# Transformer layer: differential attention, top-6 expert routing, expert MLPs, normalisation

A Trainium2 kernel in raw Bass, and a series of changes to it. Each change is traced through the code, then its result is given.

The kernel runs four stages in order: `project` forms rotated q and k, and v, `attend` does differential attention and routing, `experts` runs the expert products, and `finish` normalises the result. In `attend` every engine but Pool, which goes tile by tile, walks the same turns, 32 per batch, in the modes "first", "steady" and "last", and each step lags the scores by a constant such as `OUT` or `SLOT`. For each tile of 128 tokens the vector engine picks the top six experts and compares them into `hit`. Pool sums `hit` into `mask`, multiplies `hit` by the positions into `hit_pos`, and scatters slot entries from the reduced `pos_k`. Counting semaphores such as `hit_step`, `hit_pos_done` and `pos_k_done` order the engines, and most waits name a count that must stand for a given tile or turn.

## The inputs

The reference program's inputs, by name, type and shape:

~~~text
L0_attn_x: float32 [8, 1024, 512]
L0_attn_wq: float32 [512, 512]
L0_attn_wk: float32 [512, 512]
L0_attn_wv: float32 [512, 512]
L0_attn_wout: float32 [512, 512]
L0_attn_lambda_q1: float32 [64]
L0_attn_lambda_q2: float32 [64]
L0_attn_lambda_k1: float32 [64]
L0_attn_lambda_k2: float32 [64]
L0_attn_subln_weight: float32 [128]
L0_ffn_gate_w: float32 [64, 512]
L0_ffn_w1: float32 [64, 352, 512]
L0_ffn_w2: float32 [64, 512, 352]
L0_ffn_w3: float32 [64, 352, 512]
L0_ffn_sw1: float32 [704, 512]
L0_ffn_sw2: float32 [512, 704]
L0_ffn_sw3: float32 [704, 512]
~~~

## The kernel

This version passes the check below. Parts that the changes do not touch are left out, as marked.

~~~python
from contextlib import ExitStack
import numpy as np
import concourse.bass as bass
from concourse import mybir
F32 = mybir.dt.float32
F32R = mybir.dt.float32r
BF16 = mybir.dt.bfloat16
I32 = mybir.dt.int32
U32 = mybir.dt.uint32
ALU = mybir.AluOpType
ACT = mybir.ActivationFunctionType
AX = mybir.AxisListType
P = 128
BATCH, SEQ, DIM = 8, 1024, 512
TOKENS = BATCH * SEQ
KD = DIM // P
HALF = 64
SUBS = DIM // HALF
HEADS = SUBS // 2
VD = 2 * HALF
FREQ = HALF // 2
GROUP = P // FREQ
LAMBDA_INIT = 0.8 - 0.6 * float(np.exp(-0.3 * 12))
SCALE = 1.0 / (128**-0.5)
EPS = 1e-5
EXPERTS, TOPK, CAP, INTER = 64, 6, 128, 352
SHARED = 704
CHUNK = 512
DMA = 16
class Stage:
    def __init__(self, nc, name):
        self.nc, self.name, self.stack = nc, name, ExitStack()
    def __enter__(self):
        return self
    def __exit__(self, *error):
        return self.stack.__exit__(*error)
    def sbuf(self, name, shape, dt=F32):
        return self.stack.enter_context(self.nc.sbuf_tensor(f"{self.name}_{name}", shape, dt))
    def psum(self, name, shape, dt=F32):
        return self.stack.enter_context(self.nc.psum_tensor(f"{self.name}_{name}", shape, dt))
    def sem(self, name):
        return self.stack.enter_context(self.nc.semaphore(f"{self.name}_{name}"))
def split_product(nc, out, lhs, rhs, first, last):
    nc.tensor.matmul(out, lhs[0], rhs[0], start=first, stop=False)
    nc.tensor.matmul(out, lhs[0], rhs[1], start=False, stop=False)
    return nc.tensor.matmul(out, lhs[1], rhs[0], start=False, stop=last)
def project(nc, x_t, w_qk, w_v, rope_plain, rope_cross, q_parts, k_parts, v_parts):
    x_view = x_t.rearrange("(k p) t -> p k t", p=P)
    with Stage(nc, "proj") as st:
# ... lines 50 to 83 left out
        PAIRS = 2 * SUBS // GROUP
        VT = CHUNK // P
        chunks = 2 * BATCH
        with nc.Block() as block:
# ... lines 88 to 152 left out
            def _(dve):
# ... lines 154 to 161 left out
                def qk_low(c, m):
                    dve.wait_ge(hi_done, PAIRS * c + m + 1)
                    nc.vector.tensor_tensor(out_lo[m % 2][:], turned[m % 2][:], out_hi[m % 2][:].bitcast(F32), ALU.subtract).then_inc(lo_done, 1)
                def v_low(c, m):
                    dve.wait_ge(v_hi_done, VT * c + m + 1)
                    nc.vector.tensor_tensor(v_out[m % 2][:, :, 1, :], ps_v[m % 2][:], v_out[m % 2][:, :, 0, :].bitcast(F32), ALU.subtract).then_inc(v_lo_done, 1)
                with dve.Fori(0, BATCH) as b:
                    for half in range(2):
# ... lines 170 to 172 left out
                        for m in range(PAIRS):
# ... lines 174 to 177 left out
                            for src, table, dst, sem in ((0, plain, by_real, real_done), (1, cross, by_imag, imag_done)):
                                nc.vector.tensor_tensor(
                                    dst[i][:],
                                    ps_qk[i][:, src : src + 1, :].to_broadcast([P, 2, CHUNK]),
                                    table[m // 2][:, :, cols],
                                    ALU.mult,
                                ).then_inc(sem if src == 0 else qk_read, 1)
                            dve.wait_ge(real_done, n + 1)
                            dve.wait_ge(qk_read, n + 3)
                            nc.vector.tensor_tensor(turned[i][:], by_real[i][:], by_imag[i][:], ALU.add).then_inc(turned_done, 1)
                            if m:
                                qk_low(c, m - 1)
# ... lines 190 to 217 left out
                            for k in range(KD):
                                last = split_product(
                                    nc, ps_v[m % 2][:],
                                    (x_hi[half][:, k, toks], x_lo[half][:, k, toks]),
                                    (wv[0][:, k, :], wv[1][:, k, :]),
                                    k == 0, k == KD - 1)
                            last.then_inc(v_done, 1)
def attend(nc, q_parts, k_parts, v_parts, x, lambdas, subln, w_out, gate_t, ident_in, before_in, empty_slots, x1, x1_parts, total, slots):
    TILES = SEQ // P
    QT = 4
    QUADS = 2 * HEADS
    STEPS = QUADS * QT
    DIFF, TURN, LOW, VALUE, BACK, SQUARE, OUT, GATE, ROUTE, PLACE, SLOT = 1, 2, 3, 6, 9, 10, 24, 28, 30, 32, 34
    VALUE_TILES = [(0, 1, 2, 3), (4, 5, 6), (7,)]
    HALF_TILES = TILES // 2
    LOADS_QK = 8
    BIG = 1.0e6
    with Stage(nc, "att") as st:
        q_buf = [st.sbuf(f"q{i}", [P, 2, CHUNK], F32R) for i in range(2)]
        k_buf = [st.sbuf(f"k{i}", [P, 2, SEQ], F32R) for i in range(2)]
        v_buf = [st.sbuf(f"v{i}", [P, TILES, 2 * VD], F32R) for i in range(2)]
        prob = [[st.sbuf(f"prob{s}{i}", [P, SEQ]) for i in range(2)] for s in range(2)]
        diff = [st.sbuf(f"diff{i}", [P, SEQ]) for i in range(2)]
        diff_hi = [st.sbuf(f"diff_hi{i}", [P, TILES, CHUNK], F32R) for i in range(2)]
        diff_lo = [st.sbuf(f"diff_lo{i}", [P, TILES, CHUNK], F32R) for i in range(2)]
# ... lines 243 to 271 left out
        iota_i = st.sbuf("iota_i", [P, EXPERTS], I32)
        iota = st.sbuf("iota", [P, EXPERTS])
        token_i = st.sbuf("token_i", [P, 1], I32)
        token = st.sbuf("token", [P, 1])
# ... lines 276 to 280 left out
        x_in = [st.sbuf(f"x_in{i}", [P, DIM]) for i in range(2)]
        summed = st.sbuf("summed", [P, DIM])
        stats = st.sbuf("stats", [P, 6])
        mean_var = st.sbuf("mean_var", [P, 2])
        var_eps = st.sbuf("var_eps", [P, 1])
        neg_mean = st.sbuf("neg_mean", [P, 1])
# ... lines 287 to 294 left out
        top_val = st.sbuf("top_val", [P, 8])
        top_idx = st.sbuf("top_idx", [P, 8], U32)
        chosen = [st.sbuf(f"chosen{i}", [P, TOPK]) for i in range(2)]
        hit = st.sbuf("hit", [P, TOPK, EXPERTS])
        hit3 = st.sbuf("hit3", [P, TOPK // 2, EXPERTS])
        hit2 = st.sbuf("hit2", [P, EXPERTS])
        mask = st.sbuf("mask", [P, EXPERTS], BF16)
        mask_seen = st.sbuf("mask_seen", [P, EXPERTS], BF16)
        pos = st.sbuf("pos", [P, EXPERTS])
        hit_pos = st.sbuf("hit_pos", [P, TOPK, EXPERTS])
        pos_k = st.sbuf("pos_k", [P, TOPK])
        over = st.sbuf("over", [P, TOPK])
        first_slot = st.sbuf("first_slot", [P, TOPK])
        slot_f = st.sbuf("slot_f", [P, TOPK])
        slot_sum = st.sbuf("slot_sum", [P, TOPK])
        slot = [st.sbuf(f"slot{i}", [P, TOPK], I32) for i in range(QT)]
        entry = [st.sbuf(f"entry{i}", [P, TOPK, 2]) for i in range(QT)]
        ps_s = [st.psum(f"ps_s{s}", [P, SEQ]) for s in range(2)]
        ps_t = st.psum("ps_t", [P, TILES, P])
        ps_o = st.psum("ps_o", [P, CHUNK])
        ps_m = st.psum("ps_m", [P, 512])
        POS = slice(P, P + EXPERTS)
        weights_in, lam_loaded, consts_in, pads_out = (st.sem(n) for n in ("weights_in", "lam_loaded", "consts_in", "pads_out"))
        held = st.sem("held")
        before_done = st.sem("before_done")
        weight_step = st.sem("weight_step")
# ... lines 321 to 342 left out
        SETUP_POOL, SETUP_DVE = 6, 8
        ROUTE_STEPS, HIT_STEPS, SLOT_STEPS, RMS_STEPS, LN_STEPS = 4, 3, 4, 4, 3
        SCATTER = DMA * TOPK
        TILES_ALL = TOKENS // P
        def turns(mode):
            return range(SLOT - QT + 1 if mode == "last" else STEPS)
        def live(mode, jl, lag):
            return jl >= lag if mode == "first" else jl < lag if mode == "last" else True
        def quad(b, jl, lag):
            return QUADS * b + (jl - lag) // QT, (jl - lag) // QT % QUADS
        def tile(b, jl, lag):
            at = (jl - lag) // QT
            return TILES * b + at, at % TILES, TILES // 2 * b + at // 2
        def wait_past(eng, sem, value):
            if not isinstance(value, int) or value > 0:
                eng.wait_ge(sem, value)
        def load_qk(sp, b, q):
            th, h, i = q // HEADS, q % HEADS, q % 2
            own = slice(th * CHUNK, th * CHUNK + CHUNK)
            for s in range(2):
                src = slice((2 * h + s) * FREQ, (2 * h + s + 1) * FREQ)
                for ri in range(2):
                    at = s * HALF + ri * FREQ
                    sp.dma_start(q_buf[i][at : at + FREQ].bitcast(F32), q_parts[b, :, ri, src, own].rearrange("l f t -> f l t")).then_inc(qk_in[i], DMA)
                    sp.dma_start(k_buf[i][at : at + FREQ].bitcast(F32), k_parts[b, :, ri, src, :].rearrange("l f t -> f l t")).then_inc(qk_in[i], DMA)
        def load_v(sp, b, q):
            sp.dma_start(v_buf[q % 2][:].bitcast(F32), v_parts[b, q % HEADS].rearrange("(t p) c -> p t c", p=P)).then_inc(v_in[q % 2], DMA)
        def sp_turns(sp, b, mode):
            for jl in turns(mode):
# ... lines 372 to 388 left out
                if live(mode, jl, OUT):
                    n, k, pair = tile(b, jl, OUT)
                    if t == 0:
                        wait_past(sp, sum_done, n - 1)
                        sp.sem_inc(held, 1)
                        sp.dma_start(x_in[k % 2][:], x[bass.ds(n * P, P), :]).then_inc(x_loaded[k % 2], DMA)
# ... lines 395 to 399 left out
        def pe_turns(pe, b, mode):
            for jl in turns(mode):
# ... lines 402 to 434 left out
                if i < len(VALUE_TILES) and live(mode, jl, VALUE):
                    qn, q = quad(b, jl, VALUE)
                    if i == 0:
                        pe.wait_ge(hi_done, QT * (qn + 1))
                        pe.wait_ge(lo_done, QT * (qn + 1))
                        pe.wait_ge(lo2_done, QT * (qn + 1))
                        pe.wait_ge(v_in[q % 2], DMA * (QUADS // 2 * b + (jl - VALUE) // QT // 2 + 1))
                        wait_past(pe, raw_done, qn)
                    for c in VALUE_TILES[i]:
# ... lines 444 to 465 left out
        def pe_turn_heads(pe, b, jl):
            n, _, _ = tile(b, jl, OUT)
            pe.wait_ge(normed_done, n + 1)
            wait_past(pe, score_done, n)
            for h in range(HEADS):
                last = nc.tensor.transpose(ps_m[:, h * P : h * P + P], normed[:, h, :], ident[:])
            last.then_inc(at_done, 1)
        def pe_product(pe, b, jl):
            n, _, _ = tile(b, jl, OUT)
            pe.wait_ge(weight_step, 3)
            pe.wait_ge(at_lo_done, n + 1)
            for e in range(KD):
                last = split_product(nc, ps_m[:], (heads_t[0][:, e, :], heads_t[1][:, e, :]), (wo[0][:, e, :], wo[1][:, e, :]), e == 0, e == KD - 1)
            last.then_inc(y_done, 1)
        def pe_turn_x1(pe, b, jl):
            n, k, _ = tile(b, jl, OUT)
            pe.wait_ge(sum_done, n + 1)
            pe.wait_ge(x1_done, n + 1)
            for c in range(KD):
                last = nc.tensor.transpose(ps_m[:, c * P : c * P + P], x1_buf[k % 2][:, c * P : c * P + P], ident[:])
            last.then_inc(xt_done, 1)
        def pe_gate(pe, b, jl, mode):
            n, _, _ = tile(b, jl, GATE)
            if live(mode, jl, PLACE):
# ... lines 490 to 496 left out
                nc.tensor.matmul(ps_m[:, POS], ones[:], mask_seen[:], start=False, stop=True).then_inc(pos_done, 1)
            if live(mode, jl, GATE):
                pe.wait_ge(xt_lo_done, n + 1)
                for c in range(KD):
                    last = split_product(nc, ps_m[:, 0:EXPERTS], (x1_t[:, 0, c, :], x1_t[:, 1, c, :]), (gate[0][:, c, :], gate[1][:, c, :]), c == 0, c == KD - 1)
                last.then_inc(gate_done, 1)
        def act_turns(act, b, mode):
            for jl in turns(mode):
                piece = jl % QT
                n, k, pair = tile(b, jl, OUT)
                if piece == BACK % QT and live(mode, jl, BACK):
                    qn, _ = quad(b, jl, BACK)
                    act.wait_ge(value_done, qn + 1)
                    wait_past(act, back_done, qn)
                    nc.scalar.copy(out_t[:], ps_o[:]).then_inc(out_t_done, 1)
                if live(mode, jl, LOW):
                    _, q = quad(b, jl, LOW)
                    t = (jl - LOW) % QT
                    act.wait_ge(rest_done, STEPS * b + jl - LOW + 1)
                    nc.scalar.copy(diff_lo[q % 2][:, HALF_TILES:, t * P : t * P + P], ps_t[:, HALF_TILES:, :]).then_inc(lo2_done, 1)
                if mode == "first" and jl == QUADS:
# ... lines 518 to 520 left out
                if live(mode, jl, 0):
                    for s in range(2):
                        exp(act, b, jl, s)
                if piece == 0 and live(mode, jl, GATE):
                    act.wait_ge(lmax_done, n)
                    wait_past(act, route_step, ROUTE_STEPS * (n - 1))
                    nc.scalar.activation(score_exp[:], ps_m[:, 0:EXPERTS], ACT.Exp, bias=logit_max[:], accum_out=score_sum[:]).then_inc(score_done, 1)
                if piece == 3 and live(mode, jl, OUT):
                    act.wait_ge(xt_done, n + 1)
                    wait_past(act, gate_done, n)
                    wait_past(act, parts_stored, DMA * n)
                    nc.scalar.copy(x1_t[:, 0], ps_m[:].rearrange("p (h t) -> p h t", t=P)).then_inc(xt_hi_done, 1)
                if live(mode, jl, TURN):
                    qn, q = quad(b, jl, TURN)
                    t = (jl - TURN) % QT
                    act.wait_ge(t_done, STEPS * b + jl - TURN + 1)
                    wait_past(act, value_done, qn - 1)
                    nc.scalar.copy(diff_hi[q % 2][:, :, t * P : t * P + P], ps_t[:]).then_inc(hi_done, 1)
                if piece == BACK % QT and live(mode, jl, BACK):
                    _, q = quad(b, jl, BACK)
                    act.wait_ge(back_done, quad(b, jl, BACK)[0] + 1)
                    nc.scalar.copy(raw[:, q // HEADS, :, q % HEADS, :], ps_o[:].rearrange("p (t d) -> p t d", d=VD)).then_inc(raw_done, 1)
                if live(mode, jl, SQUARE):
                    qn, q = quad(b, jl, SQUARE)
                    h, par, t = q % HEADS, q // HEADS, (jl - SQUARE) % QT
                    act.wait_ge(raw_done, qn + 1)
                    wait_past(act, square_done, STEPS * b + jl - SQUARE)
                    nc.scalar.activation(square_junk[:], raw[:, par, t, h, :], ACT.Square, scale=VD**-0.5, accum_out=squares[:, par, t, h : h + 1]).then_inc(square_done, 1)
                if piece == 2 and live(mode, jl, OUT):
                    act.wait_ge(ln_done, n + 1)
                    wait_past(act, x1_stored[k % 2], 2 * DMA * pair)
                    wait_past(act, xt_done, n - 1)
                    nc.scalar.activation(x1_buf[k % 2][:], summed[:], ACT.Identity, bias=shift[:], scale=rstd[:]).then_inc(x1_done, 1)
                if piece == 0 and live(mode, jl, OUT):
                    act.wait_ge(at_done, n + 1)
                    wait_past(act, y_done, n)
                    nc.scalar.copy(heads_t[0][:], ps_m[:].rearrange("p (h t) -> p h t", t=P)).then_inc(at_hi_done, 1)
        def exp(act, b, jl, s):
            j, i = STEPS * b + jl, jl % 2
            act.wait_ge(max_done[s], j + 1)
            wait_past(act, diff_done, j - 1)
            if s == 0:
                q, t = jl // QT, jl % QT
                wait_past(act, normed_done, TILES * (b - 1) + QT * (q // HEADS) + t + 1)
                total = mass0[:, q // HEADS, t, q % HEADS : q % HEADS + 1]
            else:
                total = mass1[:, i : i + 1]
            nc.scalar.activation(prob[s][i][:], ps_s[s][:], ACT.Exp, bias=neg_max[:, s, i : i + 1], accum_out=total).then_inc(exp_done[s], 1)
        def dve_turns(dve, b, mode):
            for jl in turns(mode):
                piece = jl % QT
                n, k, pair = tile(b, jl, OUT)
                if live(mode, jl, LOW):
                    _, q = quad(b, jl, LOW)
                    t = (jl - LOW) % QT
                    own = (slice(None), slice(0, HALF_TILES), slice(t * P, t * P + P))
                    dve.wait_ge(hi_done, STEPS * b + jl - LOW + 1)
                    nc.vector.tensor_tensor(diff_lo[q % 2][own], ps_t[:, 0:HALF_TILES, :], diff_hi[q % 2][own].bitcast(F32), ALU.subtract).then_inc(lo_done, 1)
                if piece == 1 and live(mode, jl, OUT):
                    dve.wait_ge(at_hi_done, n + 1)
                    nc.vector.tensor_tensor(heads_t[1][:], ps_m[:].rearrange("p (h t) -> p h t", t=P), heads_t[0][:].bitcast(F32), ALU.subtract).then_inc(at_lo_done, 1)
                if live(mode, jl, DIFF):
                    i = (jl - DIFF) % 2
                    j = STEPS * b + jl - DIFF
                    q1, t1 = (jl - DIFF) // QT % QUADS, (jl - DIFF) % QT
                    dve.wait_ge(exp_done[1], j + 1)
                    nc.vector.reciprocal(mass1_inv[:, i : i + 1], mass1[:, i : i + 1]).then_inc(inv_done, 1)
                if piece == 2 and live(mode, jl, ROUTE):
                    dve_route(dve, b, jl, 0)
                if live(mode, jl, 0):
                    row_max(dve, b, jl, 0)
                if piece == 2 and live(mode, jl, ROUTE):
                    dve_route(dve, b, jl, 1)
                if live(mode, jl, 0):
                    row_max(dve, b, jl, 1)
                if piece == 0 and live(mode, jl, PLACE):
                    read_positions(dve, tile(b, jl, PLACE)[0], live(mode, jl, GATE))
                if piece == 0 and live(mode, jl, GATE):
                    dve.wait_ge(gate_done, n)
                    nc.vector.tensor_reduce(logit_max[:], ps_m[:, 0:EXPERTS], AX.X, ALU.max, negate=True).then_inc(lmax_done, 1)
                if live(mode, jl, DIFF):
                    dve.wait_ge(inv_done, j + 1)
                    nc.vector.scalar_tensor_tensor(weight2[:, i : i + 1], mass1_inv[:, i : i + 1], mass0[:, q1 // HEADS, t1, q1 % HEADS : q1 % HEADS + 1], neg_lam[:], ALU.mult, ALU.mult).then_inc(weight_done, 1)
                if piece == 2 and live(mode, jl, ROUTE):
                    dve_route(dve, b, jl, 2)
                if live(mode, jl, DIFF):
                    dve.wait_ge(weight_done, j + 1)
                    wait_past(dve, t_done, j - 1)
                    nc.vector.scalar_tensor_tensor(diff[i][:], prob[1][i][:], weight2[:, i : i + 1], prob[0][i][:], ALU.mult, ALU.add).then_inc(diff_done, 1)
                if piece == 1 and live(mode, jl, OUT):
                    dve.wait_ge(y_done, n + 1)
                    dve.wait_ge(x_loaded[k % 2], DMA * (pair + 1))
                    wait_past(dve, x1_done, n)
                    nc.vector.tensor_tensor(summed[:], ps_m[:], x_in[k % 2][:], ALU.add).then_inc(sum_done, 1)
                    dve.wait_ge(sum_done, n + 1)
                    nc.vector.bn_stats(stats[:], summed[:]).then_inc(stats_done, 1)
                    dve.wait_ge(stats_done, n + 1)
                    wait_past(dve, ln_done, n)
                    dve.sem_inc(held, 1)
                    nc.vector.bn_aggr(mean_var[:], stats[:]).then_inc(mv_done, 1)
                if piece == 2 and live(mode, jl, SLOT):
                    r = tile(b, jl, SLOT)[0]
                    dve.wait_ge(hit_pos_done, r + 1)
                    nc.vector.tensor_reduce(pos_k[:], hit_pos[:], AX.X, ALU.add).then_inc(pos_k_done, 1)
                if piece == 3 and live(mode, jl, OUT):
                    dve.wait_ge(xt_hi_done, n + 1)
                    nc.vector.tensor_tensor(x1_t[:, 1], ps_m[:].rearrange("p (h t) -> p h t", t=P), x1_t[:, 0].bitcast(F32), ALU.subtract).then_inc(xt_lo_done, 1)
        def dve_route(dve, b, jl, place):
            r, k, _ = tile(b, jl, ROUTE)
            done = ROUTE_STEPS * r
            if place == 0:
                dve.wait_ge(score_done, r + 1)
                nc.vector.reciprocal(score_inv[:], score_sum[:]).then_inc(route_step, 1)
                wait_past(dve, chosen_done, r)
                dve.sem_inc(held, 1)
                nc.vector.max(top_val[:], score_exp[:]).then_inc(route_step, 1)
            if place == 1:
                dve.wait_ge(route_step, done + 2)
                dve.sem_inc(held, 1)
                nc.vector.max_index(top_idx[:], top_val[:], score_exp[:]).then_inc(route_step, 1)
                dve.wait_ge(entry_free, r + 1)
                nc.vector.tensor_scalar(entry[k % QT][:, :, 1], top_val[:, 0:TOPK], score_inv[:], None, ALU.mult).then_inc(route_step, 1)
            if place == 2:
                dve.wait_ge(route_step, done + 3)
                wait_past(dve, hit_pos_done, r)
                nc.vector.tensor_tensor(
                    hit[:], iota[:].unsqueeze(1).to_broadcast([P, TOPK, EXPERTS]),
                    top_idx[:, 0:TOPK].unsqueeze(2).to_broadcast([P, TOPK, EXPERTS]), ALU.is_equal).then_inc(hit_step, 1)
        def read_positions(dve, n, gated):
            dve.wait_ge(pos_done, n + 1)
            if gated:
                dve.wait_ge(gate_done, n + 2)
            nc.vector.tensor_copy(pos[:], ps_m[:, POS]).then_inc(pos_read, 1)
            nc.vector.tensor_tensor(mask_seen[:], mask_seen[:], mask[:], ALU.add).then_inc(seen_done, 1)
        def row_max(dve, b, jl, s):
            i = jl % 2
            dve.wait_ge(s_done[s], STEPS * b + jl + 1)
            nc.vector.tensor_reduce(neg_max[:, s, i : i + 1], ps_s[s][:], AX.X, ALU.max, negate=True).then_inc(max_done[s], 1)
        def pool_norm(pool, n, par, t, j):
            pool.wait_ge(exp_done[0], j + 1)
            nc.gpsimd.tensor_tensor(mass_squared[:], mass0[:, par, t, :], mass0[:, par, t, :], ALU.mult).then_inc(rms_step, 1)
            pool.wait_ge(rms_step, RMS_STEPS * n + 1)
            nc.gpsimd.tensor_tensor(eps_mass[:], mass_squared[:], eps_col[:], ALU.mult).then_inc(rms_step, 1)
            pool.wait_ge(rms_step, RMS_STEPS * n + 2)
            pool.wait_ge(square_done, j + 1)
            nc.gpsimd.tensor_tensor(rms_sum[:], squares[:, par, t, :], eps_mass[:], ALU.add).then_inc(rms_step, 1)
            pool.wait_ge(rms_step, RMS_STEPS * n + 3)
            nc.gpsimd.tensor_tensor(rms[:], rms_sum[:], pow_col[:], ALU.pow).then_inc(rms_step, 1)
            pool.wait_ge(rms_step, RMS_STEPS * n + 4)
            wait_past(pool, at_done, n)
            nc.gpsimd.tensor_tensor(normed[:], raw[:, par, t, :, :], rms[:].unsqueeze(2).to_broadcast([P, HEADS, VD]), ALU.mult).then_inc(normed_done, 1)
        def pool_tiles(pool, b, final):
            for k in range(TILES):
                n = TILES * b + k
                early = n if isinstance(b, int) else TILES
                pool.wait_ge(mv_done, n + 1)
                wait_past(pool, x1_done, n)
                nc.gpsimd.tensor_tensor(var_eps[:], mean_var[:, 1:2], eps_col[:, 0:1], ALU.add).then_inc(ln_step, 1)
                nc.gpsimd.tensor_tensor(neg_mean[:], zeros[:, 0:1], mean_var[:, 0:1], ALU.subtract).then_inc(ln_step, 1)
                pool.wait_ge(ln_step, LN_STEPS * n + 2)
                nc.gpsimd.tensor_tensor(rstd[:], var_eps[:], pow_col[:, 0:1], ALU.pow).then_inc(ln_step, 1)
                pool.wait_ge(ln_step, LN_STEPS * n + 3)
                nc.gpsimd.tensor_tensor(shift[:], neg_mean[:], rstd[:], ALU.mult).then_inc(ln_done, 1)
                if early >= QT:
                    pool.wait_ge(scattered[k % QT], SCATTER * (2 * b + (k - QT) // QT + 1))
                    pool.sem_inc(entry_free, 1)
                if early >= 1:
                    pool_choose(pool, n - 1, (k - 1) % 2)
                if k < TILES - 1:
                    par, t = (k + 1) // QT, (k + 1) % QT
                    pool_norm(pool, n + 1, par, t, STEPS * b + QT * HEADS * par + QT * (HEADS - 1) + t)
                elif not final:
                    pool_norm(pool, n + 1, 0, 0, STEPS * (b + 1) + QT * (HEADS - 1))
                if early >= 2:
                    pool_scatter(pool, n - 2, k - 2)
                if early >= 1:
                    pool_hit_pos(pool, n - 1)
        def pool_hit_pos(pool, n):
            pool.wait_ge(pos_read, n + 1)
            pool.wait_ge(hit_step, HIT_STEPS * (n + 1))
            wait_past(pool, pos_k_done, n)
            nc.gpsimd.tensor_tensor(hit_pos[:], hit[:], pos[:].unsqueeze(1).to_broadcast([P, TOPK, EXPERTS]), ALU.mult).then_inc(hit_pos_done, 1)
        def pool_choose(pool, n, par):
            pool.wait_ge(route_step, ROUTE_STEPS * n + 3)
            pool.sem_inc(held, 1)
            nc.gpsimd.tensor_copy(chosen[par][:], top_idx[:, 0:TOPK]).then_inc(chosen_done, 1)
            pool.wait_ge(hit_step, HIT_STEPS * n + 1)
            nc.gpsimd.tensor_tensor(hit3[:], hit[:, 0 : TOPK // 2, :], hit[:, TOPK // 2 :, :], ALU.add).then_inc(hit_step, 1)
            pool.wait_ge(hit_step, HIT_STEPS * n + 2)
            nc.gpsimd.tensor_tensor(hit2[:], hit3[:, 0, :], hit3[:, 1, :], ALU.add).then_inc(hit_step, 1)
            pool.wait_ge(hit_step, HIT_STEPS * n + 3)
            pool.wait_ge(seen_done, n + 1)
            nc.gpsimd.tensor_tensor(mask[:], hit2[:], hit3[:, 2, :], ALU.add).then_inc(mask_done, 1)
        def pool_scatter(pool, n, at):
            par, four = at % 2, at % QT
            done = SLOT_STEPS * n
            pool.wait_ge(chosen_done, n + 1)
            pool.wait_ge(pos_k_done, n + 1)
            pool.sem_inc(held, 1)
            nc.gpsimd.tensor_scalar(over[:], pos_k[:], float(CAP), BIG, ALU.is_ge, ALU.mult).then_inc(slot_step, 1)
            nc.gpsimd.tensor_scalar(first_slot[:], chosen[par][:], float(CAP), None, ALU.mult).then_inc(slot_step, 1)
            nc.gpsimd.tensor_copy(entry[four][:, :, 0], token[:].to_broadcast([P, TOPK])).then_inc(token_done, 1)
            pool.wait_ge(slot_step, done + 2)
            nc.gpsimd.tensor_tensor(slot_f[:], first_slot[:], pos_k[:], ALU.add).then_inc(slot_step, 1)
            pool.wait_ge(token_done, 2 * n + 1)
            pool.sem_inc(held, 1)
            nc.gpsimd.tensor_scalar(token[:], token[:], float(P), None, ALU.add).then_inc(token_done, 1)
            pool.wait_ge(slot_step, done + 3)
            nc.gpsimd.tensor_tensor(slot_sum[:], slot_f[:], over[:], ALU.add).then_inc(slot_step, 1)
            pool.wait_ge(slot_step, done + 4)
            pool.sem_inc(held, 1)
            nc.gpsimd.tensor_copy(slot[four][:], slot_sum[:]).then_inc(slot_done, 1)
            pool.wait_ge(route_step, ROUTE_STEPS * (n + 1))
            pool.wait_ge(token_done, 2 * n + 2)
            pool.wait_ge(slot_done, n + 1)
            pool.sem_inc(held, 1)
            for c in range(TOPK):
                nc.gpsimd.indirect_dma_start(
                    slots, bass.IndirectOffsetOnAxis(ap=slot[four][:, c : c + 1], axis=0), entry[four][:, c, :], None,
                    bounds_check=EXPERTS * CAP - 1, oob_is_err=False,
                ).then_inc(scattered[four], DMA)
        with nc.Block() as block:
# ... lines 743 to 767 left out
            def _(pe):
                pe.wait_ge(consts_in, 2 * DMA)
                pe.wait_ge(before_done, 2)
                pe.wait_ge(setup_dve, SETUP_DVE)
                pe_turns(pe, 0, "first")
                with pe.Fori(1, BATCH) as b:
                    pe_turns(pe, b, "steady")
                pe_turns(pe, BATCH, "last")
            @block.scalar
            def _(act):
                act.wait_ge(setup_dve, 2)
                nc.scalar.activation(lam_exp[:], lam_sum[:], ACT.Exp).then_inc(setup_act, 1)
                act_turns(act, 0, "first")
                with act.Fori(1, BATCH) as b:
                    act_turns(act, b, "steady")
                act_turns(act, BATCH, "last")
            @block.vector
            def _(dve):
# ... lines 786 to 791 left out
                dve.wait_ge(setup_dve, 1)
                nc.vector.tensor_reduce(lam_sum[:], lam_prod[:], AX.X, ALU.add).then_inc(setup_dve, 1)
                nc.vector.memset(ones[:], 1.0).then_inc(setup_dve, 1)
                nc.vector.memset(mask_seen[:], 0.0).then_inc(setup_dve, 1)
                dve.wait_ge(setup_pool, SETUP_POOL)
                nc.vector.tensor_copy(iota[:], iota_i[:]).then_inc(setup_dve, 1)
                nc.vector.tensor_copy(token[:], token_i[:]).then_inc(setup_dve, 1)
                dve.wait_ge(setup_act, 1)
# ... lines 800 to 804 left out
                with dve.Fori(1, BATCH) as b:
                    dve_turns(dve, b, "steady")
                dve_turns(dve, BATCH, "last")
            @block.gpsimd
            def _(pool):
                pool.sem_inc(entry_free, QT)
                nc.gpsimd.memset(zeros[:], 0.0).then_inc(setup_pool, 1)
                nc.gpsimd.memset(pow_col[:], -0.5).then_inc(setup_pool, 1)
                nc.gpsimd.memset(eps_col[:], EPS).then_inc(setup_pool, 1)
                nc.gpsimd.iota(iota_i[:], [[1, EXPERTS]], base=0, channel_multiplier=0).then_inc(setup_pool, 1)
                nc.gpsimd.iota(token_i[:], [[0, 1]], base=0, channel_multiplier=1).then_inc(setup_pool, 1)
                nc.gpsimd.memset(square_junk[:], 0.0).then_inc(setup_pool, 1)
                pool.wait_ge(setup_pool, SETUP_POOL)
                pool.wait_ge(pads_out, 3 * DMA)
                pool.wait_ge(weights_in, 3 * DMA)
                pool.wait_ge(setup_dve, SETUP_DVE)
                nc.gpsimd.tensor_tensor(wo_raw[:], wo_raw[:], subln_col[:].unsqueeze(2).to_broadcast([P, KD, DIM]), ALU.mult).then_inc(weight_step, 1)
                pool.wait_ge(setup_act, 3)
                nc.gpsimd.tensor_tensor(wo[1][:], wo_raw[:], wo[0][:].bitcast(F32), ALU.subtract).then_inc(weight_step, 1)
                nc.gpsimd.tensor_tensor(gate[1][:], gate_raw[:], gate[0][:].bitcast(F32), ALU.subtract).then_inc(weight_step, 1)
                pool_norm(pool, 0, 0, 0, QT * (HEADS - 1))
                pool_tiles(pool, 0, False)
                with pool.Fori(1, BATCH - 1) as b:
                    pool_tiles(pool, b, False)
                pool_tiles(pool, BATCH - 1, True)
                pool_choose(pool, TILES_ALL - 1, (TILES_ALL - 1) % 2)
                pool_scatter(pool, TILES_ALL - 2, TILES_ALL - 2)
                pool_hit_pos(pool, TILES_ALL - 1)
                pool_scatter(pool, TILES_ALL - 1, TILES_ALL - 1)
def experts(nc, x1, x1_parts, slots, w13_t, w2_t, sw13_t, sw2_t, ident_in, total):
    FULL = SHARED // P
    REST = SHARED - FULL * P
    UNITS = FULL + 1
    GROUPS = TOKENS // CHUNK
    PER = EXPERTS // GROUPS
    TT = CHUNK // P
    HT = -(-INTER // P)
    LAST = INTER - (HT - 1) * P
    assert REST == HALF
    with Stage(nc, "exp") as st:
# ... lines 845 to 870 left out
        const_in, table_in, shared_in = st.sem("const_in"), st.sem("table_in"), st.sem("shared_in")
        held = st.sem("held")
        split_hi, split_lo = st.sem("split_hi"), st.sem("split_lo")
        table_t, table_done = st.sem("table_t"), st.sem("table_done")
# ... lines 875 to 888 left out
        PLAN = [["0:", 0, 1], [2, 3, 4], [5, "z0", "z1"], ["z2", "z3:", "z3"]]
        def load_x(sp, g):
            sp.dma_start(
                x_t[:].rearrange("p t l c w -> p t (l c w)").bitcast(F32),
                x1_parts[bass.ds(g * TT, TT)].rearrange("t p w -> p t w")).then_inc(xt_in, DMA)
        def load_w13(sp, e):
            sp.dma_start(w13_raw[:], w13_t[e].rearrange("(k p) n -> p k n", p=P)).then_inc(w13_in, DMA)
        def load_w2(sp, e):
            sp.dma_start(w2_raw[:, 0 : HT - 1, :], w2_t[e, 0 : (HT - 1) * P, :].rearrange("(k p) n -> p k n", p=P)).then_inc(w2_in, DMA)
            sp.dma_start(w2_raw[0:LAST, HT - 1, :], w2_t[e, (HT - 1) * P : INTER, :]).then_inc(w2_in, DMA)
        def w13_high(act, e):
            act.wait_ge(w13_in, DMA * (e + 1))
            nc.scalar.copy(w13[0][:], w13_raw[:]).then_inc(w13_hi_done, 1)
        def w2_high(act, e):
            act.wait_ge(w2_in, 2 * DMA * (e + 1))
            nc.scalar.copy(w2[0][:, 0 : HT - 1, :], w2_raw[:, 0 : HT - 1, :])
            nc.scalar.copy(w2[0][0:LAST, HT - 1, :], w2_raw[0:LAST, HT - 1, :]).then_inc(w2_hi_done, 1)
        def w13_low(dve, e):
            dve.wait_ge(w13_hi_done, e + 1)
            nc.vector.tensor_tensor(w13[1][:], w13_raw[:], w13[0][:].bitcast(F32), ALU.subtract).then_inc(w13_lo_done, 1)
        def w2_low(dve, e):
            dve.wait_ge(w2_hi_done, e + 1)
            full, rest = (slice(0, P), slice(0, HT - 1)), (slice(0, LAST), HT - 1)
            nc.vector.tensor_tensor(w2[1][full], w2_raw[full], w2[0][full].bitcast(F32), ALU.subtract)
            nc.vector.tensor_tensor(w2[1][rest], w2_raw[rest], w2[0][rest].bitcast(F32), ALU.subtract).then_inc(w2_lo_done, 1)
# ... lines 914 to 1013 left out
        def act_unit(act, g, u):
            if isinstance(u, int):
                n = UNITS * g + u
                w = P if u < FULL else REST
                act.wait_ge(up_done, n + 1 + UNITS)
                act.wait_ge(hid_done, n + 1)
                nc.scalar.activation(silu[u % 2][0:w, :], ps_ab[u % 2][0:w, 0, :], ACT.Silu).then_inc(silu_done, 1)
                act.wait_ge(hid_done, n + 3)
                if u == 0:
                    act.wait_ge(z_done, TT * (g + 1))
                nc.scalar.copy(hid_hi[0:w, u, :], hid[u % 2][0:w, :]).then_inc(hid_hi_done, 1)
# ... lines 1025 to 1069 left out
        def z_tiles(r):
            return [int(u[1]) for u in PLAN[r] if isinstance(u, str) and u[0] == "z" and u[-1] != ":"]
        def pool_after(pool, g, r):
            pool.wait_ge(added, DMA * (PER * g + r + 1))
            pool.sem_inc(ye_free, 1)
            for t in z_tiles(r):
                pool.wait_ge(z_read, TT * g + t + 1 + TT)
                pool.sem_inc(held, 1)
                nc.gpsimd.dma_start(total[bass.ds(g * CHUNK + t * P, P), :], z_buf[t][:], accum_op=ALU.add).then_inc(z_added, DMA)
        def pool_z_free(pool, g, r):
            if z_tiles(r):
                pool.wait_ge(z_added, DMA * (TT * g + z_tiles(r)[-1] + 1))
                pool.sem_inc(z_free, len(z_tiles(r)))
# ... lines 1083 to 1144 left out
            def _(act):
                act.sem_inc(ye_done, 1)
                for i in range(2):
                    act.wait_ge(shared_in, (2 + 4 * i) * DMA)
                    nc.scalar.copy(sw13[0][:, :, i * SHARED : (i + 1) * SHARED], w13_raw[:]).then_inc(split_hi, 1)
                    nc.scalar.copy(sw2[0][:, 3 * i : 3 * i + 3, :], w2_raw[:]).then_inc(split_hi, 1)
                w13_high(act, 0)
                with act.Fori(0, GROUPS - 1) as g:
                    act_group(act, g, False)
                act_group(act, GROUPS - 1, True)
# ... lines 1155 to 1190 left out
def finish(nc, total, out):
    TT = 4
    GROUPS = TOKENS // (P * TT)
    BUFS = 4
    total_v, out_v = (t[0:TOKENS, :].rearrange("(g p t) d -> g p t d", p=P, t=TT) for t in (total, out))
    with Stage(nc, "fin") as st:
# ... lines 1197 to 1212 left out
        with nc.Block() as block:
            @block.sync
            def _(sp):
                with sp.Fori(0, GROUPS // BUFS) as gg:
                    for i in range(BUFS):
                        g = BUFS * gg + i
                        sp.wait_ge(normed, g + 1)
                        sp.dma_start(a[i][:], total_v[g]).then_inc(loaded[i], DMA)
            @block.vector
            def _(dve):
                with dve.Fori(0, GROUPS // BUFS) as gg:
                    for i in range(BUFS):
                        g = BUFS * gg + i
                        dve.wait_ge(loaded[i], DMA * (gg + 1))
                        for t in range(TT):
                            last = nc.vector.bn_stats(stats[i][:, t, :], a[i][:, t, :])
                        last.then_inc(stats_done, 1)
                        dve.wait_ge(stats_done, g + 1)
                        dve.sem_inc(held, 1)
                        for t in range(TT):
                            last = nc.vector.bn_aggr(mean_var[i][:, t, :], stats[i][:, t, :])
                        last.then_inc(mv_done, 1)
            @block.gpsimd
            def _(pool):
# ... lines 1237 to 1240 left out
                with pool.Fori(0, GROUPS // BUFS) as gg:
                    for i in range(BUFS):
                        g = BUFS * gg + i
                        pool.wait_ge(mv_done, g + 1)
                        pool.wait_ge(normed, g + 1)
                        nc.gpsimd.tensor_tensor(var_eps[i][:], mean_var[i][:, :, 1], eps_col[:], ALU.add).then_inc(pool_step, 1)
                        nc.gpsimd.tensor_tensor(neg_mean[i][:], zeros[:], mean_var[i][:, :, 0], ALU.subtract).then_inc(pool_step, 1)
                        pool.wait_ge(pool_step, 3 * g + 2)
                        nc.gpsimd.tensor_tensor(rstd[i][:], var_eps[i][:], pow_col[:], ALU.pow).then_inc(pool_step, 1)
# ... lines 1250 to 1268 left out
def layer(nc, x, x_t, w_qk, w_v, w_out, lambdas, subln, gate_t, w13_t, w2_t, sw13_t, sw2_t, rope, ident, before, empty_slots, out):
    q_parts = nc.dram_tensor("q_parts", (BATCH, 2, 2, SUBS * FREQ, SEQ), F32).ap()
    k_parts = nc.dram_tensor("k_parts", (BATCH, 2, 2, SUBS * FREQ, SEQ), F32).ap()
    v_parts = nc.dram_tensor("v_parts", (BATCH, HEADS, SEQ, 2 * VD), F32).ap()
    x1 = nc.dram_tensor("x1", (TOKENS + CAP, DIM), F32).ap()
    x1_parts = nc.dram_tensor("x1_parts", (TOKENS // P, P, 2 * DIM), F32).ap()
    total = nc.dram_tensor("total", (TOKENS + CAP, DIM), F32).ap()
    slots = nc.dram_tensor("slots", (EXPERTS * CAP, 2), F32).ap()
    project(nc, x_t, w_qk, w_v, (rope[0], rope[2]), (rope[1], rope[3]), q_parts, k_parts, v_parts)
    attend(nc, q_parts, k_parts, v_parts, x, lambdas, subln, w_out, gate_t, ident, before, empty_slots, x1, x1_parts, total, slots)
    experts(nc, x1, x1_parts, slots, w13_t, w2_t, sw13_t, sw2_t, ident, total)
    finish(nc, total, out)
def shape_constants():
    inv = 1.0 / 10000.0 ** (np.arange(0, HALF, 2)[: HALF // 2].astype(np.float64) / HALF)
    angle = np.outer(np.arange(SEQ), inv)
    cos = np.tile(np.cos(angle).astype(np.float32).T, (GROUP, 1))
    sin = np.tile(np.sin(angle).astype(np.float32).T, (GROUP, 1))
# ... lines 1286 to 1290 left out
    empty[:, 0] = TOKENS + np.tile(np.arange(CAP), EXPERTS)
    return {"rope": np.ascontiguousarray(rope), "ident": ident, "before": before, "empty_slots": empty}
def by_rotation(w):
    w = w.reshape(SUBS // GROUP, GROUP, FREQ, 2, DIM)
    return w.transpose(0, 3, 1, 2, 4).reshape(DIM, DIM).T
def kernel(**inputs):
# ... lines 1297 to 1319 left out
    for name, value in arrays.items():
        arrays[name] = value = np.ascontiguousarray(value)
        args[name] = nc.dram_tensor(f"in_{name}", value.shape, mybir.dt.from_np(value.dtype), kind="ExternalInput").ap()
    out = nc.dram_tensor("out", (TOKENS, DIM), F32, kind="ExternalOutput").ap()
# ... lines 1324 to 1327 left out
~~~

## The check

Each version is built for the chip and then run in the instruction-level simulator with its race detector on. The run must end, and the outputs must be finite and agree with the reference within bounds. A version can fail by a data race (a PSUM bank conflict among them), a semaphore race, a deadlock, NaN or inf, wrong values, a read of memory that it has not written, or a refusal by the build. The simulator fills memory that was never written with NaN and refuses most reads of bytes that still belong to an earlier tile.

## Change 1, to the kernel above

This one passes the check and is taken as given; some later changes start from it.

~~~diff
--- before.py
+++ after.py
@@ -227,7 +227,7 @@
     QT = 4
     QUADS = 2 * HEADS
     STEPS = QUADS * QT
-    DIFF, TURN, LOW, VALUE, BACK, SQUARE, OUT, GATE, ROUTE, PLACE, SLOT = 1, 2, 3, 6, 9, 10, 24, 28, 30, 32, 34
+    DIFF, TURN, LOW, VALUE, BACK, SQUARE, OUT, GATE, ROUTE, HIT, PLACE, SLOT = 1, 2, 3, 6, 9, 10, 24, 28, 30, 31, 32, 36
     VALUE_TILES = [(0, 1, 2, 3), (4, 5, 6), (7,)]
     HALF_TILES = TILES // 2
     LOADS_QK = 8
@@ -585,14 +585,27 @@
                     q1, t1 = (jl - DIFF) // QT % QUADS, (jl - DIFF) % QT
                     dve.wait_ge(exp_done[1], j + 1)
                     nc.vector.reciprocal(mass1_inv[:, i : i + 1], mass1[:, i : i + 1]).then_inc(inv_done, 1)
+                if live(mode, jl, 0):
+                    row_max(dve, b, jl, 0)
+                    row_max(dve, b, jl, 1)
+                if piece == 2 and live(mode, jl, OUT):
+                    dve.wait_ge(sum_done, n + 1)
+                    nc.vector.bn_stats(stats[:], summed[:]).then_inc(stats_done, 1)
                 if piece == 2 and live(mode, jl, ROUTE):
                     dve_route(dve, b, jl, 0)
-                if live(mode, jl, 0):
-                    row_max(dve, b, jl, 0)
+                if piece == 2 and live(mode, jl, OUT):
+                    dve.wait_ge(stats_done, n + 1)
+                    wait_past(dve, ln_done, n)
+                    dve.sem_inc(held, 1)
+                    nc.vector.bn_aggr(mean_var[:], stats[:]).then_inc(mv_done, 1)
                 if piece == 2 and live(mode, jl, ROUTE):
                     dve_route(dve, b, jl, 1)
-                if live(mode, jl, 0):
-                    row_max(dve, b, jl, 1)
+                if piece == 3 and live(mode, jl, HIT):
+                    dve_hit(dve, b, jl)
+                if piece == 0 and live(mode, jl, SLOT):
+                    r = tile(b, jl, SLOT)[0]
+                    dve.wait_ge(hit_pos_done, r + 2)
+                    nc.vector.tensor_reduce(pos_k[:], hit_pos[:], AX.X, ALU.add).then_inc(pos_k_done, 1)
                 if piece == 0 and live(mode, jl, PLACE):
                     read_positions(dve, tile(b, jl, PLACE)[0], live(mode, jl, GATE))
                 if piece == 0 and live(mode, jl, GATE):
@@ -612,16 +625,6 @@
                     dve.wait_ge(x_loaded[k % 2], DMA * (pair + 1))
                     wait_past(dve, x1_done, n)
                     nc.vector.tensor_tensor(summed[:], ps_m[:], x_in[k % 2][:], ALU.add).then_inc(sum_done, 1)
-                    dve.wait_ge(sum_done, n + 1)
-                    nc.vector.bn_stats(stats[:], summed[:]).then_inc(stats_done, 1)
-                    dve.wait_ge(stats_done, n + 1)
-                    wait_past(dve, ln_done, n)
-                    dve.sem_inc(held, 1)
-                    nc.vector.bn_aggr(mean_var[:], stats[:]).then_inc(mv_done, 1)
-                if piece == 2 and live(mode, jl, SLOT):
-                    r = tile(b, jl, SLOT)[0]
-                    dve.wait_ge(hit_pos_done, r + 1)
-                    nc.vector.tensor_reduce(pos_k[:], hit_pos[:], AX.X, ALU.add).then_inc(pos_k_done, 1)
                 if piece == 3 and live(mode, jl, OUT):
                     dve.wait_ge(xt_hi_done, n + 1)
                     nc.vector.tensor_tensor(x1_t[:, 1], ps_m[:].rearrange("p (h t) -> p h t", t=P), x1_t[:, 0].bitcast(F32), ALU.subtract).then_inc(xt_lo_done, 1)
@@ -640,12 +643,13 @@
                 nc.vector.max_index(top_idx[:], top_val[:], score_exp[:]).then_inc(route_step, 1)
                 dve.wait_ge(entry_free, r + 1)
                 nc.vector.tensor_scalar(entry[k % QT][:, :, 1], top_val[:, 0:TOPK], score_inv[:], None, ALU.mult).then_inc(route_step, 1)
-            if place == 2:
-                dve.wait_ge(route_step, done + 3)
-                wait_past(dve, hit_pos_done, r)
-                nc.vector.tensor_tensor(
-                    hit[:], iota[:].unsqueeze(1).to_broadcast([P, TOPK, EXPERTS]),
-                    top_idx[:, 0:TOPK].unsqueeze(2).to_broadcast([P, TOPK, EXPERTS]), ALU.is_equal).then_inc(hit_step, 1)
+        def dve_hit(dve, b, jl):
+            r, _, _ = tile(b, jl, HIT)
+            dve.wait_ge(route_step, ROUTE_STEPS * r + 3)
+            dve.wait_ge(hit_pos_done, r + 1)
+            nc.vector.tensor_tensor(
+                hit[:], iota[:].unsqueeze(1).to_broadcast([P, TOPK, EXPERTS]),
+                top_idx[:, 0:TOPK].unsqueeze(2).to_broadcast([P, TOPK, EXPERTS]), ALU.is_equal).then_inc(hit_step, 1)
         def read_positions(dve, n, gated):
             dve.wait_ge(pos_done, n + 1)
             if gated:
@@ -684,13 +688,13 @@
                 if early >= QT:
                     pool.wait_ge(scattered[k % QT], SCATTER * (2 * b + (k - QT) // QT + 1))
                     pool.sem_inc(entry_free, 1)
-                if early >= 1:
-                    pool_choose(pool, n - 1, (k - 1) % 2)
                 if k < TILES - 1:
                     par, t = (k + 1) // QT, (k + 1) % QT
                     pool_norm(pool, n + 1, par, t, STEPS * b + QT * HEADS * par + QT * (HEADS - 1) + t)
                 elif not final:
                     pool_norm(pool, n + 1, 0, 0, STEPS * (b + 1) + QT * (HEADS - 1))
+                if early >= 1:
+                    pool_choose(pool, n - 1, (k - 1) % 2)
                 if early >= 2:
                     pool_scatter(pool, n - 2, k - 2)
                 if early >= 1:
@@ -698,7 +702,7 @@
         def pool_hit_pos(pool, n):
             pool.wait_ge(pos_read, n + 1)
             pool.wait_ge(hit_step, HIT_STEPS * (n + 1))
-            wait_past(pool, pos_k_done, n)
+            pool.wait_ge(pos_k_done, n + 1)
             nc.gpsimd.tensor_tensor(hit_pos[:], hit[:], pos[:].unsqueeze(1).to_broadcast([P, TOPK, EXPERTS]), ALU.mult).then_inc(hit_pos_done, 1)
         def pool_choose(pool, n, par):
             pool.wait_ge(route_step, ROUTE_STEPS * n + 3)
@@ -715,7 +719,7 @@
             par, four = at % 2, at % QT
             done = SLOT_STEPS * n
             pool.wait_ge(chosen_done, n + 1)
-            pool.wait_ge(pos_k_done, n + 1)
+            pool.wait_ge(pos_k_done, n + 2)
             pool.sem_inc(held, 1)
             nc.gpsimd.tensor_scalar(over[:], pos_k[:], float(CAP), BIG, ALU.is_ge, ALU.mult).then_inc(slot_step, 1)
             nc.gpsimd.tensor_scalar(first_slot[:], chosen[par][:], float(CAP), None, ALU.mult).then_inc(slot_step, 1)
@@ -814,6 +818,7 @@
                 nc.gpsimd.iota(iota_i[:], [[1, EXPERTS]], base=0, channel_multiplier=0).then_inc(setup_pool, 1)
                 nc.gpsimd.iota(token_i[:], [[0, 1]], base=0, channel_multiplier=1).then_inc(setup_pool, 1)
                 nc.gpsimd.memset(square_junk[:], 0.0).then_inc(setup_pool, 1)
+                nc.gpsimd.memset(hit_pos[:], 0.0).then_inc(hit_pos_done, 1)
                 pool.wait_ge(setup_pool, SETUP_POOL)
                 pool.wait_ge(pads_out, 3 * DMA)
                 pool.wait_ge(weights_in, 3 * DMA)
~~~

## Change 2, on top of change 1

~~~diff
--- before.py
+++ after.py
@@ -614,8 +614,6 @@
                 if live(mode, jl, DIFF):
                     dve.wait_ge(inv_done, j + 1)
                     nc.vector.scalar_tensor_tensor(weight2[:, i : i + 1], mass1_inv[:, i : i + 1], mass0[:, q1 // HEADS, t1, q1 % HEADS : q1 % HEADS + 1], neg_lam[:], ALU.mult, ALU.mult).then_inc(weight_done, 1)
-                if piece == 2 and live(mode, jl, ROUTE):
-                    dve_route(dve, b, jl, 2)
                 if live(mode, jl, DIFF):
                     dve.wait_ge(weight_done, j + 1)
                     wait_past(dve, t_done, j - 1)
@@ -702,7 +700,7 @@
         def pool_hit_pos(pool, n):
             pool.wait_ge(pos_read, n + 1)
             pool.wait_ge(hit_step, HIT_STEPS * (n + 1))
-            pool.wait_ge(pos_k_done, n + 1)
+            wait_past(pool, pos_k_done, n)
             nc.gpsimd.tensor_tensor(hit_pos[:], hit[:], pos[:].unsqueeze(1).to_broadcast([P, TOPK, EXPERTS]), ALU.mult).then_inc(hit_pos_done, 1)
         def pool_choose(pool, n, par):
             pool.wait_ge(route_step, ROUTE_STEPS * n + 3)
~~~

The change deletes the call `dve_route(dve, b, jl, 2)` and turns the `pos_k_done` wait in `pool_hit_pos` from `n + 1` into `wait_past` with `n`. Two things are to be checked: whether every `pool_hit_pos`, the first included, writes `hit_pos` only after the preceding `pos_k` reduction has read it, and whether `dve_hit` alone supplies the vector engine's `hit_step` count for each tile.

`pool_hit_pos` for tile n ≥ 1 follows `pool_scatter` for tile n - 1 on Pool, in the loop and after it. That scatter waits for `pos_k_done` at (n - 1) + 2 = n + 1. Reduction r leaves the count at r + 2, so n + 1 is reduction n - 1, the last reader of `hit_pos`; the weaker `wait_past(pool, pos_k_done, n)` is already met. For tile 0 there is no scatter and `wait_past` with 0 emits nothing. There `pool.wait_ge(pos_read, n + 1)` decides: at `b` = 1, `jl` = 0 the copy in `read_positions` is issued after reduction -1. The Trainium skill's page "PSUM — Partial Sum Buffer" gives VectorE's queue as strict FIFO, so the zeroed buffer is read before it is overwritten.

`dve_route` in the version it starts from has branches for `place == 0` and `place == 1` only, so the deleted call emitted nothing. `dve_hit` runs once in "first", eight times in each of seven steady trips and seven times in "last": 64. It adds 1 to `hit_step` per tile, and `hit3` and `hit2` add 2, which makes `HIT_STEPS` = 3. The awaited counts keep their meaning.

Verdict: it passes the check.

Result: the version passed the check.

## Change 3, on top of change 2

~~~diff
--- before.py
+++ after.py
@@ -604,7 +604,7 @@
                     dve_hit(dve, b, jl)
                 if piece == 0 and live(mode, jl, SLOT):
                     r = tile(b, jl, SLOT)[0]
-                    dve.wait_ge(hit_pos_done, r + 2)
+                    dve.wait_ge(hit_pos_done, r + 1)
                     nc.vector.tensor_reduce(pos_k[:], hit_pos[:], AX.X, ALU.add).then_inc(pos_k_done, 1)
                 if piece == 0 and live(mode, jl, PLACE):
                     read_positions(dve, tile(b, jl, PLACE)[0], live(mode, jl, GATE))
@@ -644,7 +644,7 @@
         def dve_hit(dve, b, jl):
             r, _, _ = tile(b, jl, HIT)
             dve.wait_ge(route_step, ROUTE_STEPS * r + 3)
-            dve.wait_ge(hit_pos_done, r + 1)
+            wait_past(dve, hit_pos_done, r)
             nc.vector.tensor_tensor(
                 hit[:], iota[:].unsqueeze(1).to_broadcast([P, TOPK, EXPERTS]),
                 top_idx[:, 0:TOPK].unsqueeze(2).to_broadcast([P, TOPK, EXPERTS]), ALU.is_equal).then_inc(hit_step, 1)
@@ -717,7 +717,7 @@
             par, four = at % 2, at % QT
             done = SLOT_STEPS * n
             pool.wait_ge(chosen_done, n + 1)
-            pool.wait_ge(pos_k_done, n + 2)
+            pool.wait_ge(pos_k_done, n + 1)
             pool.sem_inc(held, 1)
             nc.gpsimd.tensor_scalar(over[:], pos_k[:], float(CAP), BIG, ALU.is_ge, ALU.mult).then_inc(slot_step, 1)
             nc.gpsimd.tensor_scalar(first_slot[:], chosen[par][:], float(CAP), None, ALU.mult).then_inc(slot_step, 1)
@@ -816,7 +816,6 @@
                 nc.gpsimd.iota(iota_i[:], [[1, EXPERTS]], base=0, channel_multiplier=0).then_inc(setup_pool, 1)
                 nc.gpsimd.iota(token_i[:], [[0, 1]], base=0, channel_multiplier=1).then_inc(setup_pool, 1)
                 nc.gpsimd.memset(square_junk[:], 0.0).then_inc(setup_pool, 1)
-                nc.gpsimd.memset(hit_pos[:], 0.0).then_inc(hit_pos_done, 1)
                 pool.wait_ge(setup_pool, SETUP_POOL)
                 pool.wait_ge(pads_out, 3 * DMA)
                 pool.wait_ge(weights_in, 3 * DMA)
~~~

The change removes the `hit_pos` memset with its `hit_pos_done` increment and lowers by one the counts awaited by the `pos_k` reduction, `dve_hit` and `pool_scatter`. Two things are to be checked: whether the first `pos_k` reduction that `live` admits at `SLOT` reads a written `hit_pos`, and whether `pos_k_done` at `n + 1` in `pool_scatter` stands for tile `n`'s reduction.

The 32 turns of "first" never reach `SLOT` = 36, so the first live reduction is at `b` = 1, `jl` = 0. There (0 - 36) // 4 = -9 and `r` = 8 - 9 = -1, so `dve.wait_ge(hit_pos_done, r + 1)` asks for 0 and passes at once. With the memset gone, `pool_hit_pos` is the only writer of `hit_pos`. For tile 0 it waits for `pos_read` 1, which the copy in `read_positions` raises. That call stands after the reduction in the same turn, and the Trainium skill's page "PSUM — Partial Sum Buffer" gives VectorE's queue as strict FIFO. The reduction therefore always reads all of `hit_pos` before anything has written it.

Reduction r leaves `pos_k_done` at r + 2, because reduction -1 takes count 1. The wait `n + 1` in `pool_scatter` is then reduction n - 1, and for tile 0 it is the one over unwritten memory. This is a second fault. It is met later: the scatter of tile 0 belongs to Pool iteration 2, behind the `pool_hit_pos` of iteration 1, which itself waits for that turn's `pos_read`. The version fails on the read of unwritten `hit_pos`.

Verdict: it reads memory that it has not written, or goes out of bounds.

Result: the version read memory that it had not written, or went out of bounds.

~~~text
RuntimeError: Attempt to read data for sbuf tensor att_hit_pos (id: 117) accessed memory that's uninitialized
~~~

## Change 4, on top of change 1

~~~diff
--- before.py
+++ after.py
@@ -614,8 +614,6 @@
                 if live(mode, jl, DIFF):
                     dve.wait_ge(inv_done, j + 1)
                     nc.vector.scalar_tensor_tensor(weight2[:, i : i + 1], mass1_inv[:, i : i + 1], mass0[:, q1 // HEADS, t1, q1 % HEADS : q1 % HEADS + 1], neg_lam[:], ALU.mult, ALU.mult).then_inc(weight_done, 1)
-                if piece == 2 and live(mode, jl, ROUTE):
-                    dve_route(dve, b, jl, 2)
                 if live(mode, jl, DIFF):
                     dve.wait_ge(weight_done, j + 1)
                     wait_past(dve, t_done, j - 1)
@@ -688,6 +686,8 @@
                 if early >= QT:
                     pool.wait_ge(scattered[k % QT], SCATTER * (2 * b + (k - QT) // QT + 1))
                     pool.sem_inc(entry_free, 1)
+                if early >= 1:
+                    pool_choose(pool, n - 1, (k - 1) % 2)
                 if k < TILES - 1:
                     par, t = (k + 1) // QT, (k + 1) % QT
                     pool_norm(pool, n + 1, par, t, STEPS * b + QT * HEADS * par + QT * (HEADS - 1) + t)
~~~

The change deletes the call `dve_route(dve, b, jl, 2)` and adds a `pool_choose` call before `pool_norm`, keeping the one after it. Two things are to be checked: whether the `hit_step` counts awaited in `pool_choose` and `pool_hit_pos` still imply that `dve_hit` has written that tile's `hit`, and whether each write of `mask` is ordered against its readers through `mask_done` and `seen_done`.

Per tile `dve_hit` adds 1 to `hit_step`, and each `pool_choose` adds 2, for `hit3` and `hit2`. Two calls make 5 where `HIT_STEPS` is 3; the deleted call emitted nothing, since `dve_route` has no branch for 2. For tile 0 the first awaited count, 1, can come only from `dve_hit`. For tile 1 the count is 4, which tile 0's second call supplies by itself, so the implication is lost there.

`mask` is written twice per tile in the loop. The second write waits for the same `seen_done` at `n + 1` that the first already met, so that wait orders nothing new, and `mask_done` counts two per tile.

Tile 0's second call breaks before its `mask` line. In iteration `k` = 1 of `b` = 0 the first call waits for `hit_step` 3. After `pool_norm` the second call writes `hit3` again, and `pool.wait_ge(hit_step, HIT_STEPS * n + 2)` asks for 2, long met. `hit2` then reads `hit3` with no wait on that write. The Trainium skill's "GPSIMD Engine Reference" says completion gates semaphore waiters and does not hold back the next Pool instruction. It is a data race.

Verdict: it fails with a data race.

Result: the version failed with a data race.

~~~text
RaceCondition: Single-core race (core 0)
READ(att_hit3) without proper synchronization with prior op WRITE(att_hit3) which is Pool instruction #44, but this READ is only synchronized with Pool instructions through #41.
Prior Instruction I-7893 :  PL TensorTensor wait:S[att_hit_step]>=1 out=[dt.float32@att_hit3_set:[[192, 128], [1, 192]]] in=[dt.float32@att_hit_set:[[384, 128], [1, 192]], dt.float32@att_hit_set+192:[[384, 128], [1, 192]]] op=AluOpType.add  update:S[att_hit_step]++1
Current Instruction I-7895 :  PL TensorTensor wait:S[att_hit_step]>=2 out=[dt.float32@att_hit2_set:[[64, 128], [1, 64]]] in=[dt.float32@att_hit3_set:[[192, 128], [1, 64]], dt.float32@att_hit3_set+64:[[192, 128], [1, 64]]] op=AluOpType.add  update:S[att_hit_step]++1
~~~
